# A change to a kernel

A Trainium2 kernel in raw Bass. Each change is traced through the code before it is run; then its result is given, and at the end why.

## The inputs

From the reference program:

~~~python
kernel_name = 'mk_xattn_seq_d4_seqx_r8_3c2079'
~~~

The reference program's inputs, by name, type and shape:

~~~text
x: float32 [8, 128, 256]
ctx_2048: float32 [8, 128, 256]
mask_Bx1xSxS2_ff0: float32 [8, 1, 128, 128]
mask_1x1xSxS2_fc1: float32 [1, 1, 128, 128]
mask_Bx1xSxS2_ff1: float32 [8, 1, 128, 128]
L0_xattn_Wqkv0: float32 [3072, 128]
L0_xattn_Wqkv1: float32 [3072, 128]
L0_xattn_Winj0: float32 [3072, 128]
L0_xattn_Winj1: float32 [3072, 128]
L0_xattn_Wo: float32 [128, 1024]
L0_xattn_bo: float32 [128]
L0_xattn_r_w_bias: float32 [16, 64]
L1_xattn_Wq: float32 [256, 256]
L1_xattn_bq: float32 [256]
L1_xattn_Wk: float32 [256, 64]
L1_xattn_bk: float32 [64]
L1_xattn_Wv: float32 [256, 64]
L1_xattn_bv: float32 [64]
L1_xattn_Wo: float32 [256, 256]
L1_xattn_bo: float32 [256]
L1_xattn_gamma: float32 [256]
L1_xattn_beta: float32 [256]
L2_xattn_ln1_scale: float32 [256]
L2_xattn_ln1_offset: float32 [256]
L2_xattn_wq1: float32 [256, 2048]
L2_xattn_bq1: float32 [2048]
L2_xattn_wk1: float32 [256, 2048]
L2_xattn_bk1: float32 [2048]
L2_xattn_wv1: float32 [256, 2048]
L2_xattn_bv1: float32 [2048]
L2_xattn_wo1: float32 [2048, 256]
L2_xattn_bo1: float32 [256]
L2_xattn_bias_k1: float32 [1, 1, 16, 128]
L2_xattn_bias_v1: float32 [1, 1, 16, 128]
L2_xattn_ln2_scale: float32 [256]
L2_xattn_ln2_offset: float32 [256]
L2_xattn_wq2: float32 [256, 2048]
L2_xattn_bq2: float32 [2048]
L2_xattn_wk2: float32 [256, 2048]
L2_xattn_bk2: float32 [2048]
L2_xattn_wv2: float32 [256, 2048]
L2_xattn_bv2: float32 [2048]
L2_xattn_wo2: float32 [2048, 256]
L2_xattn_bo2: float32 [256]
L2_xattn_bias_k2: float32 [1, 1, 16, 128]
L2_xattn_bias_v2: float32 [1, 1, 16, 128]
L2_xattn_ln_mlp_scale: float32 [256]
L2_xattn_ln_mlp_offset: float32 [256]
L2_xattn_w_fc1: float32 [256, 1024]
L2_xattn_b_fc1: float32 [1024]
L2_xattn_w_fc2: float32 [1024, 256]
L2_xattn_b_fc2: float32 [256]
L3_xattn_ln1_s: float32 [256]
L3_xattn_ln1_b: float32 [256]
L3_xattn_w_qkv: float32 [256, 768]
L3_xattn_b_qkv: float32 [768]
L3_xattn_w_ao: float32 [256, 256]
L3_xattn_b_ao: float32 [256]
L3_xattn_ln2_s: float32 [256]
L3_xattn_ln2_b: float32 [256]
L3_xattn_w_q: float32 [256, 256]
L3_xattn_b_q: float32 [256]
L3_xattn_w_kv: float32 [256, 512]
L3_xattn_b_kv: float32 [512]
L3_xattn_w_co: float32 [256, 256]
L3_xattn_b_co: float32 [256]
L3_xattn_ln3_s: float32 [256]
L3_xattn_ln3_b: float32 [256]
L3_xattn_w1: float32 [256, 1024]
L3_xattn_b1: float32 [1024]
L3_xattn_w2: float32 [1024, 256]
L3_xattn_b2: float32 [256]
~~~

## The kernel

This version passes the check below. Parts that the changes do not touch are left out, as marked.

~~~python
from contextlib import ExitStack
import numpy as np
import concourse.bass as bass
from concourse import mybir
F32 = mybir.dt.float32
F32R = mybir.dt.float32r
ALU = mybir.AluOpType
ACT = mybir.ActivationFunctionType
AX = mybir.AxisListType
P = 128
B = 8
D = 256
KC = D // P
T = B * P
NPAIR = 8
# ... lines 16 to 18 left out
COLS = {}
# ... lines 20 to 28 left out
class Shared:
    def __init__(self, nc, ctx, ins):
        self.nc, self.ctx, self.ins = nc, ctx, ins
        self.shared = {}
        def sb(name, shape, dtype=F32):
            return ctx.enter_context(nc.sbuf_tensor(name, shape, dtype))
        with nc.sbuf_tensor("big", [P, 8192], F32) as big:
            self.big = big
        self.split = sb("split_sources", [P, 2, 2, KC, T], F32R)
        self.wS = sb("split_pair_weights", [P, 2, 3 * KC * D], F32R)
        self.x = sb("x_residual", [P, B, D])
        self.hT = sb("hT", [P, KC, T])
        self.cT = sb("ctxT", [P, KC, T])
        self.qT = sb("qT", [P, 2 * T])
        self.kT = sb("kT", [P, 2 * B * (P + 1)])
# ... lines 44 to 50 left out
        self.wA = sb("weights_a", [P, 2048])
        self.wB = sb("weights_b", [P, 2 * D + 2])
# ... lines 53 to 55 left out
        self.rows = sb("bias_rows", [P, len(ROWS), D])
        self.bv = sb("value_bias_rows", [P, 2, D])
# ... lines 58 to 71 left out
    def row(self, name):
        return self.rows[:, ROWS.index(name), :]
    def col(self, name):
        at, n = COLS[name]
        return self.cols[:, at:at + n]
# ... lines 77 to 85 left out
    def sem(self, name):
        return self.ctx.enter_context(self.nc.semaphore(name))
class Count:
    def __init__(self, sem, base):
        self.sem, self.base = sem, base
def wait(e, count, value):
    if isinstance(count, Count):
        e.wait_ge(count.sem, count.base + value)
    else:
        e.wait_ge(count, value)
class Ring:
    def __init__(self, kinds, depth):
        self.kinds, self.depth = kinds, depth
# ... lines 99 to 106 left out
class Layer0:
    SCALE = 64 ** -0.5
    PACK = 12 * P + 1
    def __init__(self, g):
# ... lines 111 to 113 left out
        self.w_loaded = s("l0_pair_weights_loaded")
        self.wo_loaded = s("l0_wo_loaded")
        self.consts_set = s("l0_key_zeros_set")
        self.s_full = s("l0_s_bank_full")
        self.s_free = s("l0_s_bank_free")
        self.v_full = s("l0_values_in_bank")
        self.v_ready = s("l0_values_ready")
# ... lines 121 to 125 left out
        self.acc_done = s("l0_acc_units_done")
# ... lines 127 to 147 left out
        self.wo = g.wB[:, 0:P]
# ... lines 149 to 151 left out
        self.bo = g.col("l0_bo")
        self.eps = g.eps[:, 0:1]
    def sp(self, e):
        g, ins = self.g, self.g.ins
        e.dma_start(self.z, ins["x_dbl"].rearrange("p (b l) -> p b l", b=B)).then_inc(self.loaded, 16)
        e.dma_start(g.wA[:, 0:self.PACK], ins["l0_w"][0]).then_inc(self.w_loaded, 16)
        e.dma_start(self.u, ins["ctx_dbl"].rearrange("p (b l) -> p b l", b=B)).then_inc(self.loaded, 16)
        e.dma_start(g.consts[:, :], ins["consts"]).then_inc(self.loaded, 16)
        e.dma_start(g.cols[:, :], ins["cols"]).then_inc(self.loaded, 16)
        e.dma_start(self.wo, ins["l0_wo"][0]).then_inc(self.wo_loaded, 16)
        e.dma_start(g.cT[:, :, :], ins["ctxT"]).then_inc(self.loaded, 16)
        e.dma_start(g.rows[:, :, :].rearrange("p r n -> p (r n)"),
                    ins["rows"].broadcast_to([P, len(ROWS) * D])).then_inc(self.loaded, 16)
        def pair(p):
            e.wait_ge(self.v_ready, 8 * p)
            e.wait_ge(self.s_free, 24 * p - 16)
            e.dma_start(g.wA[:, 0:self.PACK], self.at(ins["l0_w"], p)).then_inc(self.w_loaded, 16)
            e.wait_ge(self.acc_done, 8 * p)
            e.dma_start(self.wo, self.at(ins["l0_wo"], p)).then_inc(self.wo_loaded, 16)
        with e.Fori(1, NPAIR) as p:
            pair(p)
    @staticmethod
    def at(array, p):
        return array[bass.ds(p, 1)].rearrange("a p n -> (a p) n")
    def pe(self, e):
# ... lines 177 to 183 left out
        def project_qk(p):
            e.wait_ge(self.w_loaded, 16 * (p + 1))
            n = 0
            for q in range(2):
                for chunk in range(2):
                    for half in range(2):
# ... lines 190 to 194 left out
                        mm.then_inc(self.s_full, 1)
                        n += 1
        def project_v(b, p):
            if b >= 2:
                e.wait_ge(self.v_ready, 8 * p + b - 1)
# ... lines 200 to 206 left out
        def scores(u, it, p):
# ... lines 208 to 210 left out
            e.matmul(bank[it][:, :], self.qT[:, u, it * P:it * P + P],
                     self.kz[:, u, :, :], start=True, stop=True).then_inc(self.s_full, 1)
        def transposes(u, jt, p):
            if jt == 0:
                e.wait_ge(self.norm0, 8 * p + u + 1)
                e.wait_ge(self.norm1, 8 * p + u + 1)
                if u == 0:
                    e.wait_ge(self.v_ready, 8 * p + 7)
# ... lines 219 to 227 left out
        def context(u, h, p):
            if h == 0:
                if u == 0:
                    e.wait_ge(self.v_ready, 8 * p + 8)
# ... lines 232 to 240 left out
        def output(u, p, first):
            e.wait_ge(self.ctx, 8 * p + u + 1)
            if u == 0:
                e.wait_ge(self.wo_loaded, 16 * (p + 1))
            e.matmul(g.acc[u // 2][:, (u % 2) * D:(u % 2) * D + D], self.wo, g.cx[:, u % 2, :],
                     start=first and u % 2 == 0, stop=True, skip_group_check=True)\
                .then_inc(self.acc_done, 1)
# ... lines 248 to 295 left out
    def act(self, e):
        g = self.g
        bank = g.pS
        def evacuate_qk(p):
            n = 0
            for q in range(2):
                for chunk in range(2):
                    for half in range(2):
                        e.wait_ge(self.s_full, 24 * p + n + 1)
# ... lines 305 to 313 left out
        def exps(u, it, p):
            e.wait_ge(self.nmax, 16 * p + 2 * u + it + 1)
            e.wait_ge(self.s_full, 24 * p + 8 + 2 * u + it + 1)
# ... lines 317 to 319 left out
            for h in range(2):
                i = e.activation(self.E[:, u % 4, it, h, :], bank[it][:, h * D:h * D + D], ACT.Exp,
                                 bias=self.st[:, 1, u % 4, it, h:h + 1], scale=self.SCALE,
# ... lines 323 to 355 left out
    def dve(self, e):
        g = self.g
        bank = g.pS
        def maxes(u, it, p):
            e.wait_ge(self.s_full, 24 * p + 8 + 2 * u + it + 1)
# ... lines 361 to 380 left out
        def evacuate_c(u, p):
            e.wait_ge(self.c_full, 8 * p + u + 1)
            if not (isinstance(p, int) and p == 0 and u < 2):
                e.wait_ge(self.acc_done, 8 * p + u - 1)
            e.tensor_copy(g.cx[:, u % 2, :], g.pC[:, 0:D]).then_inc(self.ctx, 1)
        def evacuate_v(b, p):
            e.wait_ge(self.v_full, 8 * p + b + 1)
            e.tensor_copy(g.v[:, b, :], (g.pT, g.pC)[b % 2][:, 0:D]).then_inc(self.v_ready, 1)
# ... lines 389 to 415 left out
        for c in range(4):
            e.wait_ge(self.acc_done, 8 * (NPAIR - 1) + 2 * c + 2)
# ... lines 418 to 433 left out
    def pool(self, e):
        g = self.g
        e.memset(self.kz[64:128, :, 0, :], 0.0).then_inc(self.consts_set, 1)
        e.wait_ge(self.consts_set, 1)
        e.memset(self.kz[0:64, :, 1, :], 0.0).then_inc(self.consts_set, 1)
        e.wait_ge(self.consts_set, 2)
        e.memset(self.eps, 1e-5).then_inc(self.consts_set, 1)
        e.wait_ge(self.consts_set, 3)
        e.memset(g.eps[:, 1:2], -0.5).then_inc(self.consts_set, 1)
        def pair(p):
            for u in range(B):
                e.wait_ge(self.rec, 16 * p + 2 * u + 1)
                e.tensor_tensor(self.E[:, u % 4, 0, :, :], self.E[:, u % 4, 0, :, :],
                                self.st[:, 3, u % 4, 0, :].unsqueeze(2).broadcast_to([P, 2, D]),
                                ALU.mult).then_inc(self.norm0, 1)
        pair(0)
        with e.Fori(1, NPAIR) as p:
            pair(p)
class NormT:
    def __init__(self, g, name, dst, x_ready, prev, norm=None, split=False):
        self.g, self.dst, self.x_ready, self.prev, self.norm = g, dst, x_ready, prev, norm
        self.split = split
        if split:
            (self.hi, self.lo) = g.counts("norm_t_split", high_ready=B, low_ready=B)
        (self.stats, self.aggr, self.veps, self.rstd, self.h, self.t_full, self.done) = g.counts(
            "norm_t" if norm else "plain_t", stats_ready=B, mean_var_ready=B, var_eps_ready=B, rstd_ready=B,
            normalised_ready=B, transposed_in_bank=B, transposed_ready=B)
        self.bn = g.st[:, 64:112].rearrange("p (b k) -> p b k", b=B)
        self.mv = g.st[:, 112:128].rearrange("p (b k) -> p b k", b=B)
        self.ve = g.st[:, 128:136]
        self.rs = g.st[:, 136:144]
        self.banks = [g.pT, g.pC]
    def sp(self, e):
        pass
    def dve(self, e):
# ... lines 469 to 471 left out
        for b in range(B + 3):
# ... lines 473 to 484 left out
            if 1 <= b <= B:
# ... lines 486 to 489 left out
                e.tensor_scalar(g.hn[:, c % 4, :], g.x[:, c, :], self.mv[:, c, 0:1],
                                self.rs[:, c:c + 1], ALU.subtract, ALU.mult).then_inc(self.h.sem, 1)
    def pool(self, e):
        g = self.g
        if not self.norm:
            return
        for b in range(B):
            wait(e, self.aggr, b + 1)
            e.tensor_scalar(self.ve[:, b:b + 1], self.mv[:, b, 1:2], 1e-5, None, ALU.add)\
                .then_inc(self.veps.sem, 1)
            wait(e, self.veps, b + 1)
            e.tensor_tensor(self.rs[:, b:b + 1], self.ve[:, b:b + 1], g.eps[:, 1:2], ALU.pow)\
                .then_inc(self.rstd.sem, 1)
            wait(e, self.rstd, b + 1)
    def pe(self, e):
        g = self.g
        for sem, value in self.prev:
            wait(e, sem, value)
        for b in range(B):
            if self.norm:
                wait(e, self.h, b + 1)
            else:
                wait(e, self.x_ready[0], self.x_ready[1](b))
            if b >= 2:
                wait(e, self.done, b - 1)
            for c in range(KC):
                src = g.hn[:, b % 4, c * P:c * P + P] if self.norm else g.x[:, b, c * P:c * P + P]
                mm = e.transpose(self.banks[b % 2][:, c * P:c * P + P], src, g.ident)
            mm.then_inc(self.t_full.sem, 1)
# ... lines 519 to 537 left out
    def read_x(self):
        return (self.h, B) if self.norm else (self.t_full, B)
    def drained(self):
        return [(self.done, B)] + ([(self.hi, B), (self.lo, B)] if self.split else [])
class SplitContext:
    def __init__(self, g, free):
        self.g, self.free = g, free
        self.hi, self.lo = g.sem("context_high_ready"), g.sem("context_low_ready")
    def sp(self, e):
        pass
    pe = pool = sp
    def act(self, e):
        g = self.g
        for sem, value in self.free:
            wait(e, sem, value)
        for c in range(KC):
            for half in range(2):
                ts = slice(half * HALF, half * HALF + HALF)
                e.activation(g.split[:, 0, 0, c, ts], g.cT[:, c, ts], ACT.Copy).then_inc(self.hi, 1)
    def dve(self, e):
        g = self.g
        for c in range(KC):
            for half in range(2):
                ts = slice(half * HALF, half * HALF + HALF)
                e.wait_ge(self.hi, 2 * c + half + 1)
                e.tensor_tensor(g.split[:, 0, 1, c, ts], g.cT[:, c, ts],
                                g.split[:, 0, 0, c, ts].bitcast(F32), ALU.subtract).then_inc(self.lo, 1)
    def drained(self):
        return [(self.lo, 4)]
class Project:
    def __init__(self, g, name, prev, w_loaded, q_src, kv_src, wq, wk, wv, bq, bk, bv, groups):
        self.g, self.prev, self.w_loaded = g, prev, w_loaded
        self.srcs, self.ws, self.bs = (q_src, kv_src), (wq, wk), (bq, bk)
        self.kv_src, self.wv, self.bv, self.groups = kv_src, wv, bv, groups
        (self.full, self.qk, self.vs, self.ones) = g.counts(
            "project", projection_in_bank=16, q_k_ready=8, v_ready=B, v_ones_set=2)
        self.qT = g.qT[:, :].rearrange("p (m t) -> p m t", m=2)
        self.kT = g.kT[:, 0:2 * T].rearrange("p (m t) -> p m t", m=2)
        self.vx = g.big[:, 4096:8192].rearrange("p (b g n) -> p b g n", b=B, g=4)
        self.banks = g.acc
    def sp(self, e):
        pass
    def pe(self, e):
        for sem, value in self.prev + self.w_loaded:
            wait(e, sem, value)
        n = 0
        for which in range(2):
            for m in range(2):
                for half in range(2):
                    if n >= 4:
                        wait(e, self.qk, n - 3)
# ... lines 589 to 596 left out
        for b in range(B):
            if b < 4:
                wait(e, self.qk, 5 + b)
# ... lines 600 to 605 left out
    def act(self, e):
        n = 0
        for which, dst in enumerate((self.qT, self.kT)):
            for m in range(2):
                for half in range(2):
                    wait(e, self.full, n + 1)
                    e.activation(dst[:, m, half * HALF:half * HALF + HALF], self.banks[n % 4][:, :],
                                 ACT.Identity, bias=self.bs[which][:, m:m + 1]).then_inc(self.qk.sem, 1)
# ... lines 614 to 623 left out
    def pool(self, e):
        for sem, value in self.prev:
            wait(e, sem, value)
        e.memset(self.vx[:, :, 0:self.groups, 64:65], 1.0).then_inc(self.ones.sem, 1)
        wait(e, self.ones, 1)
        e.memset(self.vx[:, :, 0:self.groups, 65:128], 0.0).then_inc(self.ones.sem, 1)
    def drained(self):
        return [(self.qk, 8), (self.vs, B), (self.ones, 2)]
class SmallHeads:
    def __init__(self, g, name, prev, hd, scale, multiply, masks_ready):
        self.g, self.prev, self.hd, self.scale, self.multiply = g, prev, hd, scale, multiply
# ... lines 635 to 649 left out
        self.kT = g.kT[:, 0:2 * T].rearrange("p (m t) -> p m t", m=2)
# ... lines 651 to 660 left out
    def sp(self, e):
        pass
# ... lines 663 to 665 left out
    def pool(self, e):
        for sem, value in self.prev + self.masks_ready:
            wait(e, sem, value)
        for n in range(self.N + 1):
            if n < self.N:
                b, _, m, h = self.unit(n)
                if n >= 3:
                    wait(e, self.s_full, n - 2)
                e.tensor_tensor(self.km[:, n % 3], self.kT[:, m, b * P:b * P + P].unsqueeze(1)
                                .broadcast_to([P, 4, P]),
                                self.heads[:, h:h + 4].unsqueeze(2).broadcast_to([P, 4, P]),
                                ALU.mult).then_inc(self.keys.sem, 1)
            if self.multiply and n >= 1:
                k = n - 1
                b = self.unit(k)[0]
                wait(e, self.scaled, k + 1)
                e.tensor_tensor(self.sm[:, k % 4], self.sm[:, k % 4], self.amask(b), ALU.subtract)\
                    .then_inc(self.masked.sem, 1)
# ... lines 684 to 689 left out
    def pe(self, e):
        g = self.g
        for sem, value in self.prev:
            wait(e, sem, value)
        for s in range(self.N + 4):
            if s < self.N:
# ... lines 696 to 700 left out
                e.matmul(self.bS[n % 2][:, :], self.qT[:, m, b * P:b * P + P], self.km[:, n % 3],
                         start=True, stop=True).then_inc(self.s_full.sem, 1)
# ... lines 703 to 721 left out
    def act(self, e):
        for s in range(self.N + 2):
# ... lines 724 to 729 left out
            if n < self.N:
# ... lines 731 to 733 left out
                for j in range(4):
                    i = e.activation(self.E[:, n % 4, j, :], self.sm[:, n % 4, j, :], ACT.Exp,
                                     bias=self.mn[:, n % 4, j:j + 1], scale=-1.0)
                i.then_inc(self.exp.sem, 1)
    def dve(self, e):
        g, hd = self.g, self.hd
        for sem, value in self.masks_ready:
            wait(e, sem, value)
        for s in range(self.N + 5):
            n = s
            if n < self.N:
                b = self.unit(n)[0]
                wait(e, self.s_full, n + 1)
# ... lines 747 to 759 left out
            if n >= 0:
# ... lines 761 to 767 left out
                step, first = (P, hd * gr) if hd == 8 else (P + hd, 0)
# ... lines 769 to 773 left out
    def drained(self):
        return [(self.done, self.N), (self.pt, self.N)]
class OutProject:
    def __init__(self, g, name, prev, heads, wo, bo, x_read, w_loaded):
        self.g, self.prev, self.heads, self.wo, self.bo = g, prev, heads, wo, bo
        self.x_read, self.w_loaded = x_read, w_loaded
        (self.xb, self.t_full, self.cx, self.o_full, self.x) = g.counts(
            "out_project", x_plus_bias_ready=B, transposed_in_bank=B, contextT_ready=B,
            output_in_bank=B, x_ready=B)
        self.bT = [g.acc[2], g.acc[3]]
        self.bO = [g.pS[0], g.pS[1]]
    def sp(self, e):
        pass
    def pool(self, e):
        pass
    def add_bias(self, e):
        wait(e, *self.x_read)
# ... lines 791 to 793 left out
    def pe(self, e):
        g = self.g
        for sem, value in self.prev + self.w_loaded:
            wait(e, sem, value)
        for s in range(B + 1):
            if s < B:
                b = s
                if b >= 2:
                    wait(e, self.cx, b - 1)
                for c in range(KC):
                    mm = e.transpose(self.bT[b % 2][:, c * P:c * P + P], g.v[:, b, c * P:c * P + P],
                                     g.ident)
                mm.then_inc(self.t_full.sem, 1)
            b = s - 1
            if b >= 0:
                wait(e, self.cx, b + 1)
                if b >= 2:
                    wait(e, self.x, b - 1)
                for c in range(KC):
                    mm = e.matmul(self.bO[b % 2][:, 0:D], g.cx[:, b % 2, c * P:c * P + P],
                                  self.wo[:, c, :], start=c == 0, stop=c == KC - 1)
                mm.then_inc(self.o_full.sem, 1)
# ... lines 816 to 829 left out
    def drained(self):
        return [(self.x, B), (self.cx, B)]
class NormRows:
    def __init__(self, g, name, x_ready, eps, gamma, beta):
        self.g, self.x_ready, self.eps, self.gamma, self.beta = g, x_ready, eps, gamma, beta
        (self.stats, self.aggr, self.veps, self.rstd, self.h, self.scaled, self.x) = g.counts(
            "norm_rows", stats_ready=B, mean_var_ready=B, var_eps_ready=B, rstd_ready=B,
            normalised_ready=B, scaled_ready=B, x_ready=B)
        self.bn = g.st[:, 64:112].rearrange("p (b k) -> p b k", b=B)
        self.mv = g.st[:, 112:128].rearrange("p (b k) -> p b k", b=B)
        self.ve = g.st[:, 128:136]
        self.rs = g.st[:, 136:144]
    def sp(self, e):
        pass
    pe = act = sp
    def dve(self, e):
        g = self.g
        for b in range(B + 1):
# ... lines 848 to 852 left out
            if b >= 1:
                c = b - 1
                wait(e, self.rstd, c + 1)
                e.tensor_scalar(g.x[:, c, :], g.x[:, c, :], self.mv[:, c, 0:1],
                                self.rs[:, c:c + 1], ALU.subtract, ALU.mult).then_inc(self.h.sem, 1)
    def pool(self, e):
        g = self.g
        for b in range(B):
            wait(e, self.aggr, b + 1)
            e.tensor_scalar(self.ve[:, b:b + 1], self.mv[:, b, 1:2], self.eps, None, ALU.add)\
                .then_inc(self.veps.sem, 1)
            wait(e, self.veps, b + 1)
            e.tensor_tensor(self.rs[:, b:b + 1], self.ve[:, b:b + 1], g.eps[:, 1:2], ALU.pow)\
                .then_inc(self.rstd.sem, 1)
            wait(e, self.h, b + 1)
            e.tensor_tensor(g.x[:, b, :], g.x[:, b, :], self.gamma, ALU.mult).then_inc(self.scaled.sem, 1)
            wait(e, self.scaled, b + 1)
            e.tensor_tensor(g.x[:, b, :], g.x[:, b, :], self.beta, ALU.add).then_inc(self.x.sem, 1)
            wait(e, self.x, b + 1)
class Mlp:
    def __init__(self, g, name, prev, func, b1, b2, x_read, ins_names, w_free):
        self.g, self.prev, self.func, self.b1, self.b2, self.x_read = g, prev, func, b1, b2, x_read
        self.ins_names, self.w_free = ins_names, w_free
        (self.w_loaded, self.xb, self.f_full, self.gelu, self.o_full, self.x) = g.counts(
            "mlp", weights_loaded=32, x_plus_bias_ready=B, hidden_in_bank=16,
            gelu_ready=16, output_in_bank=B, x_ready=B)
        self.gT = g.big[:, :].rearrange("p (f t) -> p f t", f=8)
        self.bO = [g.pS[0], g.pS[1], g.pT, g.pC]
    def sp(self, e):
        pass
    def load(self, e):
        g = self.g
        for sem, value in self.w_free:
            wait(e, sem, value)
        e.dma_start(g.w1[:, :, :], g.ins[self.ins_names[0]]).then_inc(self.w_loaded.sem, 16)
        e.dma_start(g.w2[:, :, :], g.ins[self.ins_names[1]]).then_inc(self.w_loaded.sem, 16)
    def pool(self, e):
        wait(e, *self.x_read)
        for b in range(B):
            e.tensor_tensor(self.g.x[:, b, :], self.g.x[:, b, :], self.b2, ALU.add)\
                .then_inc(self.xb.sem, 1)
    def pe(self, e):
        g = self.g
        for sem, value in self.prev:
            wait(e, sem, value)
        wait(e, self.w_loaded, 32)
        n = 0
        for half in range(2):
            for f in range(8):
                if n >= 4:
                    wait(e, self.gelu, n - 3)
                for c in range(KC):
                    mm = e.matmul(g.acc[n % 4][:, :], g.w1[:, c, f * P:f * P + P],
                                  g.hT[:, c, half * HALF:half * HALF + HALF],
                                  start=c == 0, stop=c == KC - 1)
# ... lines 908 to 917 left out
    def act(self, e):
        n = 0
        for half in range(2):
            for f in range(8):
                wait(e, self.f_full, n + 1)
                e.activation(self.gT[:, f, half * HALF:half * HALF + HALF], self.g.acc[n % 4][:, :],
                             self.func, bias=self.b1[:, f:f + 1]).then_inc(self.gelu.sem, 1)
                n += 1
    def dve(self, e):
        g = self.g
        for b in range(B):
            wait(e, self.xb, b + 1)
            wait(e, self.o_full, b + 1)
            e.tensor_tensor(g.x[:, b, :], self.bO[b % 4][:, 0:D], g.x[:, b, :], ALU.add)\
                .then_inc(self.x.sem, 1)
    def drained(self):
        return [(self.x, B), (self.gelu, 16)]
PARTS = [(c, left, right) for c in range(KC) for left, right in ((0, 0), (0, 1), (1, 0))]
# ... lines 936 to 944 stand in the diff
         self.w_hi, self.w_lo) = g.counts(
            "cross", pair_weights_loaded=16 * NPAIR, value_rows_loaded=16 * NPAIR,
            wo_loaded=16 * NPAIR, value_bias_ready=NPAIR, learnt_key_ready=2 * NPAIR,
            x_plus_bias_ready=B, s_bank_full=16 * NPAIR, s_bank_free_by_act=16 * NPAIR, values_in_bank=8 * NPAIR,
            values_ready=8 * NPAIR, t_bank_full=8 * NPAIR, probsT_ready=8 * NPAIR,
            c_bank_full=8 * NPAIR, ctx_ready=8 * NPAIR, acc_units_done=8 * NPAIR,
            max_ready=8 * NPAIR, negmax_ready=8 * NPAIR, recip_ready=8 * NPAIR,
            probs_normalised=8 * NPAIR, x_ready=B, weights_high_ready=NPAIR,
            weights_low_ready=2 * NPAIR)
        self.w = g.wS[:, :, :].rearrange("p k (q c n) -> p k q c n", q=3, c=KC)
        self.bias = g.wA[:, 3 * KC * D:self.PACK]
        self.wo = g.wB[:, 0:2 * D].rearrange("p (h n) -> p h n", h=2)
        self.bias_v = g.wB[:, 2 * D:2 * D + 2]
        self.qT = g.qT[:, :].rearrange("p (h t) -> p h t", h=2)
        self.kT = g.kT[:, :].rearrange("p (h b t) -> p h b t", h=2, b=B)
        self.E = g.E[:, :, 0:2 * (P + 1)].rearrange("p n (h t) -> p n h t", h=2)
        self.PT = g.PT[:, :, 0:D].rearrange("p n (h t) -> p n h t", h=2)
        self.st = g.st[:, 192:224].rearrange("p (k n h) -> p k n h", k=4, n=4)
        self.ring = Ring(["act"] * 16, 2)
    def sp(self, e):
        g, ins, at = self.g, self.g.ins, Layer0.at
        w, rows, wo = (ins[f"{k}{self.layer}"] for k in ("l2_w_", "l2_bv_", "l2_wo_"))
        def first(a):
            return a[0:1].rearrange("a p n -> (a p) n")
        for sem, value in self.w_free:
            wait(e, sem, value)
# ... lines 971 to 976 stand in the diff
            e.dma_start(g.wA[:, 0:self.PACK], at(w, p)).then_inc(self.w_loaded.sem, 16)
            e.dma_start(bv, rows[bass.ds(p, 1)].broadcast_to([P, 2 * D])).then_inc(self.bv_loaded.sem, 16)
            wait(e, self.acc_done, 8 * p)
            e.dma_start(g.wB[:, :], at(wo, p)).then_inc(self.wo_loaded.sem, 16)
    def pe(self, e):
        g = self.g
        bank = g.pS
        def claim(n, p):
            need = self.ring.before(n, p)
            if need is not None:
                wait(e, self.s_free, need[1])
        def project_qk(p):
            wait(e, self.w_lo, 2 * p + 1)
            n = 0
            for q in range(2):
                for h in range(2):
                    for half in range(2):
                        claim(n, p)
                        for i, (c, kw, ks) in enumerate(PARTS):
                            mm = e.matmul(bank[n % 2][:, :], self.w[:, kw, q, c, h * P:h * P + P],
                                          g.split[:, 1 - q, ks, c, half * HALF:half * HALF + HALF],
                                          start=i == 0, stop=i == len(PARTS) - 1)
                        mm.then_inc(self.s_full.sem, 1)
                        n += 1
        def project_v(b, p):
            if b >= 2:
                wait(e, self.v_ready, 8 * p + b - 1)
            elif not (isinstance(p, int) and p == 0):
                wait(e, (self.pt, self.ctx)[b], 8 * p)
            if b == 0:
                wait(e, self.w_lo, 2 * p + 2)
            for i, (c, kw, ks) in enumerate(PARTS):
                mm = e.matmul((g.pT, g.pC)[b % 2][:, 0:D], g.split[:, 0, ks, c, b * P:b * P + P],
                              self.w[:, kw, 2, c, :], start=i == 0, stop=i == len(PARTS) - 1)
            mm.then_inc(self.v_full.sem, 1)
        def scores(u, p):
            claim(8 + u, p)
            if u == 0:
                wait(e, self.s_free, 16 * p + 8)
                wait(e, self.bk, 2 * p + 2)
            for h in range(2):
                mm = e.matmul(bank[u % 2][:, h * (P + 1):(h + 1) * (P + 1)],
                              self.qT[:, h, u * P:u * P + P], self.kT[:, h, u, :],
                              start=True, stop=True)
            mm.then_inc(self.s_full.sem, 1)
        def transposes(u, p):
            wait(e, self.norm, 8 * p + u + 1)
            if u == 0:
                wait(e, self.v_ready, 8 * p + 7)
            if not (isinstance(p, int) and p == 0 and u == 0):
# ... lines 1027 to 1030 left out
        def context(u, p):
            wait(e, self.pt, 8 * p + u + 1)
            if u == 0:
                wait(e, self.v_ready, 8 * p + 8)
            if not (isinstance(p, int) and p == 0 and u == 0):
# ... lines 1036 to 1040 left out
        def output(u, p, first):
            wait(e, self.ctx, 8 * p + u + 1)
            if u == 0:
                wait(e, self.wo_loaded, 16 * (p + 1))
            for h in range(2):
                mm = e.matmul(g.acc[u // 2][:, (u % 2) * D:(u % 2) * D + D],
                              g.cx[:, u % 2, h * P:h * P + P], self.wo[:, h, :],
                              start=first and h == 0 and u % 2 == 0, stop=True,
                              skip_group_check=True)
            mm.then_inc(self.acc_done.sem, 1)
        def steps(slots, p, first):
            for s in slots:
# ... lines 1053 to 1061 left out
                if 0 <= s - 4 < B:
                    output(s - 4, p, first)
        for sem, value in self.prev:
            wait(e, sem, value)
# ... lines 1066 to 1069 left out
        def pair(p, first):
            steps(range(B, B + 1), p - 1, first)
            project_qk(p)
            steps(range(B + 1, B + 4), p - 1, first)
# ... lines 1074 to 1080 left out
    def act(self, e):
        g = self.g
        bank = g.pS
        def evacuate_qk(p):
            n = 0
            for q in range(2):
                for h in range(2):
                    for half in range(2):
                        wait(e, self.s_full, 16 * p + n + 1)
                        bias = self.bias[:, 2 * q + h:2 * q + h + 1]
                        if q == 0:
                            i = e.activation(self.qT[:, h, half * HALF:half * HALF + HALF],
                                             bank[n % 2][:, :], ACT.Identity, bias=bias)
                        else:
                            i = e.activation(self.kT[:, h, 4 * half:4 * half + 4, 0:P],
                                             bank[n % 2][:, :].rearrange("p (b t) -> p b t", b=4),
                                             ACT.Identity, bias=bias)
                        i.then_inc(self.s_free.sem, 1)
                        n += 1
        def exps(u, p):
            wait(e, self.nmax, 8 * p + u + 1)
            if not isinstance(p, int) or p > 0 or u >= 4:
                wait(e, self.t_full, 8 * p + u - 3)
                wait(e, self.norm, 8 * p + u - 3)
            for h in range(2):
                i = e.activation(self.E[:, u % 4, h, :], bank[u % 2][:, h * (P + 1):(h + 1) * (P + 1)],
                                 ACT.Exp, bias=self.st[:, 1, u % 4, h:h + 1], scale=self.SCALE,
# ... lines 1108 to 1127 left out
    def dve(self, e):
        g = self.g
        bank = g.pS
        bias_v = self.bias_v.unsqueeze(2).broadcast_to([P, 2, P])
        def evacuate_v(b, p):
            if b == 0:
                wait(e, self.bvx, p + 1)
                wait(e, self.bk, 2 * p + 2)
            wait(e, self.v_full, 8 * p + b + 1)
            e.tensor_tensor(g.v[:, b, :], (g.pT, g.pC)[b % 2][:, 0:D], g.bv[:, 0, :], ALU.add)\
                .then_inc(self.v_ready.sem, 1)
        def maxes(u, p):
            wait(e, self.s_full, 16 * p + 8 + u + 1)
# ... lines 1141 to 1145 left out
        def normalise(u, p):
# ... lines 1147 to 1149 left out
            e.tensor_tensor(self.E[:, u % 4, :, 0:P], self.E[:, u % 4, :, 0:P],
                            self.st[:, 3, u % 4, :].unsqueeze(2).broadcast_to([P, 2, P]),
                            ALU.mult).then_inc(self.norm.sem, 1)
        def evacuate_c(u, p):
            wait(e, self.c_full, 8 * p + u + 1)
            if u == 0:
                wait(e, self.wo_loaded, 16 * (p + 1))
            if not (isinstance(p, int) and p == 0 and u < 2):
                wait(e, self.acc_done, 8 * p + u - 1)
# ... lines 1159 to 1171 left out
                if 0 <= s - 3 < B:
                    evacuate_c(s - 3, p)
        def pair(p):
            for b in range(4):
                evacuate_v(b, p)
            steps(range(B), p)
        pair(0)
        with e.Fori(1, NPAIR) as p:
            steps(range(B, B + 4), p - 1)
            pair(p)
        steps(range(B, B + 4), NPAIR - 1)
        for b in range(B):
            wait(e, self.xb, b + 1)
            wait(e, self.acc_done, 8 * (NPAIR - 1) + 2 * (b // 2) + 2)
            e.tensor_tensor(g.x[:, b, :], g.acc[b // 2][:, (b % 2) * D:(b % 2) * D + D],
# ... lines 1187 to 1218 stand in the diff
    done = g.sem("stored")
    for b in range(B):
        wait(e, ready, base[b])
        e.dma_start(g.out[b], g.x[:, b, :]).then_inc(done, 16)
    e.wait_ge(done, 16 * B)
def build_program(nc, ins, out, stop=None):
    with ExitStack() as ctx:
        g = Shared(nc, ctx, ins)
        g.out = out
        stages, last = plan(g, stop)
        block = ctx.enter_context(nc.Block())
        @block.sync
        def _(e):
            for s in stages:
                s.sp(e)
            store(g, e, *last)
        @block.tensor
        def _(e):
            for s in stages:
                s.pe(e)
        @block.scalar
        def _(e):
            for s in stages:
                s.act(e)
        @block.vector
        def _(e):
            for s in stages:
                s.dve(e)
        @block.gpsimd
        def _(e):
            for s in stages:
                s.pool(e)
class Loads:
    def __init__(self, g, name, loads, free=()):
        self.g, self.loads, self.free = g, loads, free
        self.sem = g.sem(f"{name}_loaded")
    def sp(self, e):
        for sem, value in self.free:
            wait(e, sem, value)
        for dst, src in self.loads:
            e.dma_start(dst, src).then_inc(self.sem, 16)
    def pe(self, e):
        pass
# ... lines 1262 to 1264 left out
class AdditiveMask:
    def __init__(self, g, name, loaded, free):
        self.g, self.loaded, self.free = g, loaded, free
        self.sem = g.sem(f"{name}_amask_ready")
    def pool(self, e):
        for sem, value in self.loaded + self.free:
            wait(e, sem, value)
        e.tensor_scalar(self.g.amask[:, :, :], self.g.mask[:, :, :], -1.0, 10000.0, ALU.add, ALU.mult)\
            .then_inc(self.sem, 1)
    def pe(self, e):
        pass
    act = dve = sp = pe
    def done(self):
        return [(self.sem, 1)]
def plan(g, stop):
    ins, col, row = g.ins, g.col, g.row
    by_batch = lambda sem: (sem, lambda b: b + 1)
    w1 = g.w1[:, :, :].rearrange("p c n -> p (c n)")
    l1_loads = Loads(g, "l1", [(w1[:, 0:1792], ins["l1_w"]), (g.mask[:, :, :], ins["mask0"])])
    l0 = Layer0(g)
    stages = [l1_loads, l0]
    x_l0 = (l0.x_done, lambda b: 2 * (b // 2) + 2)
    l0_end = [(l0.x_done, 8), (l0.f_sd, 4)]
    if stop and stop[0] == "0":
        return stages, (x_l0[0], [x_l0[1](b) for b in range(B)])
    wq, wk = (w1[:, i:i + 512].rearrange("p (c n) -> p c n", c=KC) for i in (0, 512))
    wv = w1[:, 1024:1280].rearrange("p (c n) -> p c n", c=KC)
    wo = w1[:, 1280:1792].rearrange("p (c n) -> p c n", c=KC)
    t1 = NormT(g, "transpose_l1", g.hT, x_l0, l0_end)
    p1 = Project(g, "l1_p", t1.drained(), l1_loads.done(), g.hT, g.cT, wq, wk, wv, col("l1_bq"),
                 col("l1_bk"), row("l1_bv"), 1)
    a1 = SmallHeads(g, "l1_a", p1.drained(), 8, 8 ** -0.5, False, l1_loads.done())
# ... lines 1297 to 1319 stand in the diff
    wc = g.wC[:, :]
    s_loads = Loads(g, "l3_self", [(wa, ins["l3_self"])], [(a3.acc_done, 64)])
    c_loads = Loads(g, "l3_cross", [(wc, ins["l3_cross"])])
    am1 = AdditiveMask(g, "l3_self", masks.done(), [])
    three = lambda w, n: w[:, 0:KC * n].rearrange("p (c n) -> p c n", c=KC)
    wqkv, wao = three(wa, 3 * D), wa[:, 1536:2048].rearrange("p (c n) -> p c n", c=KC)
    wq3, wkv3 = three(wc, D), wc[:, 512:1536].rearrange("p (c n) -> p c n", c=KC)
    wco = wc[:, 1536:2048].rearrange("p (c n) -> p c n", c=KC)
    t5 = NormT(g, "l3_t1", g.hT, by_batch(m2.x), m2.drained(), (col("l3_ln1_s"), col("l3_ln1_b")))
    p5 = Project(g, "l3_p1", t5.drained(), s_loads.done(), g.hT, g.hT, wqkv[:, :, 0:D],
                 wqkv[:, :, D:2 * D], wqkv[:, :, 2 * D:3 * D], col("l3_bq"), col("l3_bk"),
                 row("l3_bv"), 4)
    a5 = SmallHeads(g, "l3_a1", p5.drained(), 16, 0.25, True, masks.done() + am1.done())
    a5.one_mask = True
    o5 = OutProject(g, "l3_o1", a5.drained(), 16, wao, row("l3_b_ao"), t5.read_x(), [])
    masks2 = Loads(g, "l3_masks2", [(g.mask[:, :, :], ins["mask2"])], a5.drained())
    am2 = AdditiveMask(g, "l3_cross", masks2.done(), a5.drained())
    t6 = NormT(g, "l3_t2", g.hT, by_batch(o5.x), o5.drained(), (col("l3_ln2_s"), col("l3_ln2_b")))
    p6 = Project(g, "l3_p2", t6.drained(), c_loads.done(), g.hT, g.cT, wq3, wkv3[:, :, 0:D],
                 wkv3[:, :, D:2 * D], col("l3_bq2"), col("l3_bk2"), row("l3_bv2"), 4)
    a6 = SmallHeads(g, "l3_a2", p6.drained(), 16, 0.25, True, masks2.done() + am2.done())
    o6 = OutProject(g, "l3_o2", a6.drained(), 16, wco, row("l3_b_co"), t6.read_x(), [])
    t7 = NormT(g, "l3_t3", g.hT, by_batch(o6.x), o6.drained(), (col("l3_ln3_s"), col("l3_ln3_b")))
    m3 = Mlp(g, "l3_m", t7.drained(), ACT.Gelu_apprx_tanh, col("l3_b1"), row("l3_b2"), t7.read_x(),
             ("l3_w1", "l3_w2"), [(m2.x, B)])
    stages += [s_loads, c_loads, MlpLoads(m3), am1, t5, p5, BiasAhead(o5), a5, o5, masks2, am2, t6, p6,
               BiasAhead(o6), a6, o6, t7, m3]
    return stages, (m3.x, list(range(1, B + 1)))
class BiasAhead:
    def __init__(self, stage):
# ... lines 1350 to 1355 stand in the diff
class MlpLoads:
    def __init__(self, mlp):
        self.mlp = mlp
    def sp(self, e):
        self.mlp.load(e)
    def pe(self, e):
        pass
    act = dve = pool = pe
def layout(a):
    f = {k: np.asarray(v) for k, v in a.items()}
    c = np.ascontiguousarray
    out = {}
    out["x_dbl"] = c(f["x"].transpose(1, 0, 2).reshape(P, B * D))
    out["ctx_dbl"] = c(f["ctx_2048"].transpose(1, 0, 2).reshape(P, B * D))
    out["ctxT"] = c(f["ctx_2048"].reshape(T, KC, P).transpose(2, 1, 0))
    w = np.stack([f["L0_xattn_Wqkv0"], f["L0_xattn_Winj0"], f["L0_xattn_Wqkv1"], f["L0_xattn_Winj1"]])
    w = w.reshape(4, 3, NPAIR, P, P).transpose(2, 4, 1, 0, 3).reshape(NPAIR, P, 12 * P)
    rwb = f["L0_xattn_r_w_bias"].reshape(NPAIR, P, 1)
# ... lines 1374 to 1377 left out
    wk = np.broadcast_to(f["L1_xattn_Wk"].reshape(D, 8, 1, 8), (D, 8, 4, 8)).reshape(D, D)
    bk = np.broadcast_to(f["L1_xattn_bk"].reshape(8, 1, 8), (8, 4, 8)).reshape(D)
# ... lines 1380 to 1382 left out
    w, wo, rows = [], [], []
    for i in "12":
        n = lambda name: f[f"L2_xattn_{name}{i}"]
        m = np.stack([n("wq"), n("wk"), n("wv")]).reshape(3, KC, P, NPAIR, D)
        m = m.transpose(3, 2, 0, 1, 4).reshape(NPAIR, P, 3 * KC * D)
        bias = np.stack([n(k).reshape(NPAIR, 2, P) for k in ("bq", "bk", "bias_k")])
        w.append(np.concatenate([m, bias.transpose(1, 3, 0, 2).reshape(NPAIR, P, 6)], axis=2))
        m = n("wo").reshape(NPAIR, 2, P, D).transpose(0, 2, 1, 3).reshape(NPAIR, P, 2 * D)
        wo.append(np.concatenate([m, n("bias_v").reshape(NPAIR, 2, P).transpose(0, 2, 1)], axis=2))
        rows.append(np.stack([n("bv").reshape(NPAIR, D), n("bias_v").reshape(NPAIR, D)], axis=1)
                    .reshape(NPAIR, 2 * D))
    for i in range(2):
        out[f"l2_w_{i}"], out[f"l2_wo_{i}"], out[f"l2_bv_{i}"] = c(w[i]), c(wo[i]), c(rows[i])
# ... lines 1396 to 1405 left out
    rows = {"l1_bv": np.concatenate([f["L1_xattn_bv"], np.zeros(D - 64, np.float32)]),
            "l3_bv": b_qkv[2 * D:], "l3_bv2": b_kv[D:]}
    cols = {"l1_bk": bk, "l3_bq": b_qkv[0:D], "l3_bk": b_qkv[D:2 * D], "l3_bq2": f["L3_xattn_b_q"],
            "l3_bk2": b_kv[0:D]}
    named = lambda name: f[name[0:2].upper() + "_xattn" + name[2:]]
    out["rows"] = c(np.concatenate([rows[n] if n in rows else named(n) for n in ROWS]).reshape(1, -1))
    out["cols"] = c(np.concatenate([(cols[n] if n in cols else named(n)).reshape(-1, P).T
                                    for n in COLS], axis=1))
    row = np.arange(P)[:, None]
    out["consts"] = np.concatenate([
        np.eye(P, dtype=np.float32), np.full((P, P), 1.0 / P, np.float32),
        (row // 8 == np.arange(16)[None, :]).astype(np.float32),
        (row // 16 == np.arange(8)[None, :]).astype(np.float32)], axis=1)
    return out
def kernel(**inputs):
# ... lines 1421 to 1424 left out
    ins = {k: nc.dram_tensor("in_" + k, a.shape, F32, kind="ExternalInput").ap() for k, a in arrays.items()}
    out = nc.dram_tensor("out", (B, P, D), F32, kind="ExternalOutput").ap()
    build_program(nc, ins, out)
    r = run_bass_kernel_spmd(nc, [{"in_" + k: a for k, a in arrays.items()}], core_ids=[0])
    return r.results[0]["out"]
~~~

## The check

Each version is built for the chip and then run in the instruction-level simulator with its race detector on. The run must end, and the outputs must be finite and agree with the reference within bounds. A version can fail by a data race, a semaphore race, a deadlock, NaN or inf, wrong values, a read of memory that it has not written, or a refusal by the build. The simulator fills memory that was never written with NaN and refuses most reads of bytes that still belong to an earlier tile.

## Change 1, to the kernel above

~~~diff
--- before.py
+++ after.py
@@ -936,9 +936,9 @@
 class CrossAttention:
     SCALE = 128 ** -0.5
     PACK = 3 * KC * D + 6
-    def __init__(self, g, name, layer, prev, x_read, bo, w_free):
+    def __init__(self, g, name, layer, prev, x_read, bo, w_free, wo_free):
         self.g, self.layer, self.prev, self.x_read, self.bo = g, layer, prev, x_read, bo
-        self.w_free = w_free
+        self.w_free, self.wo_free = w_free, wo_free
         (self.w_loaded, self.bv_loaded, self.wo_loaded, self.bvx, self.bk, self.xb,
          self.s_full, self.s_free, self.v_full, self.v_ready, self.t_full, self.pt, self.c_full,
          self.ctx, self.acc_done, self.max, self.nmax, self.rec, self.norm, self.x,
@@ -971,6 +971,8 @@
         bv = g.bv[:, :, :].rearrange("p k n -> p (k n)")
         e.dma_start(g.wA[:, 0:self.PACK], first(w)).then_inc(self.w_loaded.sem, 16)
         e.dma_start(bv, rows[0:1].broadcast_to([P, 2 * D])).then_inc(self.bv_loaded.sem, 16)
+        for sem, value in self.wo_free:
+            wait(e, sem, value)
         e.dma_start(g.wB[:, :], first(wo)).then_inc(self.wo_loaded.sem, 16)
         with e.Fori(1, NPAIR) as p:
             wait(e, self.v_ready, 8 * p)
@@ -1187,32 +1189,34 @@
                             g.x[:, b, :], ALU.add).then_inc(self.x.sem, 1)
     def pool(self, e):
         g = self.g
-        def prepare(p):
-            wait(e, self.w_loaded, 16 * (p + 1))
-            wait(e, self.bv_loaded, 16 * (p + 1))
-            e.tensor_tensor(g.bv[:, 0, :], g.bv[:, 0, :], g.bv[:, 1, :], ALU.subtract)\
-                .then_inc(self.bvx.sem, 1)
-            n = 3 * KC * D
-            e.tensor_copy(g.wS[:, 0, :], g.wA[:, 0:n]).then_inc(self.w_hi.sem, 1)
-            wait(e, self.w_hi, p + 1)
-            qk = 2 * KC * D
-            e.tensor_tensor(g.wS[:, 1, 0:qk], g.wA[:, 0:qk], g.wS[:, 0, 0:qk].bitcast(F32),
-                            ALU.subtract).then_inc(self.w_lo.sem, 1)
-            if not (isinstance(p, int) and p == 0):
-                wait(e, self.s_full, 16 * p)
-            e.tensor_tensor(g.wS[:, 1, qk:n], g.wA[:, qk:n], g.wS[:, 0, qk:n].bitcast(F32),
-                            ALU.subtract).then_inc(self.w_lo.sem, 1)
-            for h in range(2):
-                e.tensor_copy(self.kT[:, h, :, P], self.bias[:, 4 + h:5 + h].broadcast_to([P, B]))\
-                    .then_inc(self.bk.sem, 1)
         for sem, value in self.prev:
             wait(e, sem, value)
-        prepare(0)
+        self.learnt_keys(e)
         wait(e, *self.x_read)
         for b in range(B):
             e.tensor_tensor(g.x[:, b, :], g.x[:, b, :], self.bo, ALU.add).then_inc(self.xb.sem, 1)
         with e.Fori(1, NPAIR) as p:
-            prepare(p)
+            self.prepare(e, p)
+            self.learnt_keys(e)
+    def prepare(self, e, p):
+        g = self.g
+        wait(e, self.w_loaded, 16 * (p + 1))
+        wait(e, self.bv_loaded, 16 * (p + 1))
+        e.tensor_tensor(g.bv[:, 0, :], g.bv[:, 0, :], g.bv[:, 1, :], ALU.subtract)\
+            .then_inc(self.bvx.sem, 1)
+        n, qk = 3 * KC * D, 2 * KC * D
+        e.tensor_copy(g.wS[:, 0, :], g.wA[:, 0:n]).then_inc(self.w_hi.sem, 1)
+        wait(e, self.w_hi, p + 1)
+        e.tensor_tensor(g.wS[:, 1, 0:qk], g.wA[:, 0:qk], g.wS[:, 0, 0:qk].bitcast(F32),
+                        ALU.subtract).then_inc(self.w_lo.sem, 1)
+        if not (isinstance(p, int) and p == 0):
+            wait(e, self.s_full, 16 * p)
+        e.tensor_tensor(g.wS[:, 1, qk:n], g.wA[:, qk:n], g.wS[:, 0, qk:n].bitcast(F32),
+                        ALU.subtract).then_inc(self.w_lo.sem, 1)
+    def learnt_keys(self, e):
+        for h in range(2):
+            e.tensor_copy(self.kT[:, h, :, P], self.bias[:, 4 + h:5 + h].broadcast_to([P, B]))\
+                .then_inc(self.bk.sem, 1)
     def drained(self):
         return [(self.x, B)]
 def store(g, e, ready, base):
@@ -1297,23 +1301,23 @@
     o1 = OutProject(g, "l1_o", a1.drained(), 8, wo, row("l1_bo"), t1.read_x(), [])
     n1 = NormRows(g, "l1_n", by_batch(o1.x), 1e-6, row("l1_gamma"), row("l1_beta"))
     split = SplitContext(g, [(l0.acc_done, 64), (l0.f_x, 4)])
-    stages += [t1, split, p1, BiasAhead(o1), a1, o1, n1]
+    t2 = NormT(g, "l2_t1", g.hT, by_batch(n1.x), o1.drained(), (col("l2_ln1_scale"), col("l2_ln1_offset")),
+               True)
+    a2 = CrossAttention(g, "l2_a1", 0, t2.drained() + split.drained(), t2.read_x(), row("l2_bo1"),
+                        [(l0.acc_done, 64)], [])
+    stages += [t1, split, FirstPair(a2), p1, BiasAhead(o1), a1, o1, n1]
     if stop and stop[0] == "1":
         return stages, (n1.x, list(range(1, B + 1)))
     masks = Loads(g, "l3_masks", [(g.mask[:, 0, :], ins["mask1"])], a1.drained())
-    t2 = NormT(g, "l2_t1", g.hT, by_batch(n1.x), o1.drained(), (col("l2_ln1_scale"), col("l2_ln1_offset")),
-               True)
-    a2 = CrossAttention(g, "l2_a1", 0, t2.drained() + split.drained(), t2.read_x(), row("l2_bo1"),
-                        [(l0.acc_done, 64)])
     t3 = NormT(g, "l2_t2", g.hT, by_batch(a2.x), a2.drained(), (col("l2_ln2_scale"), col("l2_ln2_offset")),
                True)
     a3 = CrossAttention(g, "l2_a2", 1, t3.drained(), t3.read_x(), row("l2_bo2"),
-                        [(a2.acc_done, 64)])
+                        [(a2.v_ready, 64)], [(a2.acc_done, 64)])
     t4 = NormT(g, "l2_t3", g.hT, by_batch(a3.x), a3.drained(),
                (col("l2_ln_mlp_scale"), col("l2_ln_mlp_offset")))
     m2 = Mlp(g, "l2_m", t4.drained(), ACT.Gelu, col("l2_b_fc1"), row("l2_b_fc2"), t4.read_x(),
              ("l2_w1", "l2_w2"), o1.drained())
-    stages += [masks, t2, MlpLoads(m2), a2, t3, a3, t4, m2]
+    stages += [masks, t2, MlpLoads(m2), a2, FirstPair(a3), t3, a3, t4, m2]
     if stop and stop[0] == "2":
         return stages, (m2.x, list(range(1, B + 1)))
     wa = g.wA[:, :]
@@ -1350,6 +1354,14 @@
         self.stage = stage
     def pool(self, e):
         self.stage.add_bias(e)
+    def pe(self, e):
+        pass
+    act = dve = sp = pe
+class FirstPair:
+    def __init__(self, stage):
+        self.stage = stage
+    def pool(self, e):
+        self.stage.prepare(e, 0)
     def pe(self, e):
         pass
     act = dve = sp = pe
~~~

### Trace

1. The hunks in order.
 - `CrossAttention.__init__` takes a further `wo_free` list; nothing on the chip changes.
 - `CrossAttention.sp` waits on `wo_free` between the first `bv` load and the first `g.wB` load. Semaphores touched: `acc_done` for the second instance, none for the first (`[]`).
 - `CrossAttention.pool` loses its nested `prepare`. It becomes a method `prepare(e, p)` touching `g.bv`, `g.wS`, `g.wA`, with `bvx`, `w_hi`, `w_lo`, plus a method `learnt_keys(e)` touching `kT[..., P]` and `bk`. The first `prepare(0)` leaves this stage and no longer follows the `self.prev` waits.
 - `plan` builds `t2` and `a2` earlier, puts `FirstPair(a2)` between `split` and `p1`, puts `FirstPair(a3)` between `a2` and `t3`, and changes `a3`'s `w_free` to `a2.v_ready` 64 with `wo_free` `a2.acc_done` 64.
 - `FirstPair` is a new class: its `pool` runs `prepare(e, 0)`, its other engines pass.

2. Construction. `t2` uses `n1.x` and `o1.drained()`, and `n1` and `o1` are both built above it. `a2` uses `t2`, `split` and `l0`, all built already. `FirstPair` is a module class and resolves when `plan` runs. Between the old and the new place of `t2` and `a2` only `BiasAhead(o1)`, which takes no semaphore, and `masks` were built, the latter a `Loads` that uses `g.sem` and takes no `g.counts` range, so `a2` is still the first user of the "cross" counts. Both constructor calls give the new argument. No new operand form appears: the Pool instructions are the same ones, on SBUF tensors only. Nothing here stops the build.

3. Order of each queue. `build_program` walks `stages` for every engine, so each engine's stream is one in-order list. After the change the list begins `l1_loads, l0, t1, split, FirstPair(a2), p1, BiasAhead(o1), a1, o1, n1, masks, t2, MlpLoads(m2), a2, FirstPair(a3), t3, ...`.
 Pool stream: `l1_loads` and `l0`; `t1` returns at once (`if not self.norm: return`, and `t1` is built without `norm`); `split` passes (`pe = pool = sp`); then `FirstPair(a2).prepare(0)`; then `p1.pool`, the bias, `a1.pool` and the rest.
 SP stream: the loads of `l1_loads` and `l0`; nothing from `t1`, `split`, `FirstPair`, `p1`, `BiasAhead`, `a1`, `o1` and `n1`; then `masks.sp`, `MlpLoads(m2).sp`, and only then `a2.sp`.

4. First Pool wait of the moved block: `wait(e, self.w_loaded, 16 * (p + 1))` with p = 0, so 16 above `a2`'s base. Which instruction raises it? The printed increments are the two `e.dma_start(g.wA[:, 0:self.PACK], ...).then_inc(self.w_loaded.sem, 16)` lines in `CrossAttention.sp`. For `a2` the first one follows `w_free`, `(l0.acc_done, 64)`. That value by itself is reachable: Layer0 makes 8 pairs x 8 outputs = 64, and its Pool part, `pair(0)` then the `Fori`, lies ahead of `FirstPair` in the Pool stream. So `w_free` is no obstacle. The remaining question is whether SP can get as far as `a2.sp`.

5. What stands before `a2.sp` on SP. `masks = Loads(g, "l3_masks", [(g.mask[:, 0, :], ins["mask1"])], a1.drained())`, and `Loads.sp` says `for sem, value in self.free: wait(e, sem, value)` before its `dma_start`. So SP stops at `a1.done` >= N and `a1.pt` >= N. After it, `MlpLoads(m2)` calls `load`, which waits on `w_free = o1.drained()`, that is `o1.x` 8 and `o1.cx` 8. Both lie in stages past `a1`. Hence `a2`'s weight DMA is issued only after the whole of `a1` and `o1`.

6. Can `a1` finish while Pool waits in `FirstPair(a2)`? `a1` is `SmallHeads(g, "l1_a", p1.drained(), ...)`, and `Project.drained` returns `[(self.qk, 8), (self.vs, B), (self.ones, 2)]`. `SmallHeads.pe` opens with `for sem, value in self.prev: wait(e, sem, value)`, so PE needs `ones` at 2. The two increments of `ones` are the memsets in `Project.pool`: `self.vx[:, :, 0:self.groups, 64:65]` and `[..., 65:128]`. `p1` is the first `Project`, so no other one can have raised it. `p1.pool` is behind `FirstPair(a2)` on Pool.
 Pool does not pass a waiting instruction: the Trainium skill's GPSIMD material gives one instruction broadcast from one sequencer, and its TensorE page lists the queue as strict FIFO. The blocked `wait_ge` therefore keeps both memsets from issuing, and `ones` stays at 0.

7. Hand run with numbers.
 - Pool: finishes Layer0 pair 7, then waits for `a2.w_loaded` >= 16; value 0.
 - SP: has issued Layer0's pair 7 loads, then waits at `masks.sp` for `a1.done` and `a1.pt` at N; both 0.
 - PE: runs `t1` and `p1` (its printed waits are `prev`, `w_loaded`, `qk`), then waits in `a1.pe` for `ones` 2; value 0.
 - DVE: drains `split` and the values of `p1`, then in `a1.dve` waits `self.s_full, n + 1` with n = 0; PE has issued no score, so 0.
 - ACT: finishes `p1`; its waits in `a1` are partly left out, but it can be fed only by scores that never come.
 The ring closes: Pool on SP, SP on DVE and the other engines of `a1`, those on PE, PE on Pool. Nothing outside it raises any of the four values.

8. Could the left-out lines break the ring? Lines 696-700 and 703-721 belong to later work of `a1.pe`, after the printed `prev` wait. The increments of `done` and `pt` are not printed, but DVE waits for `s_full` in its first trip and the `s_full` increment stands on the printed matmul of PE. Apart from `ones`, `a1.pool` writes `self.km`, which that matmul reads, and it too is behind `FirstPair`. Both routes lead back to Pool.

9. The old order, for comparison of that one wait: `prepare(0)` stood in `a2.pool`, after `p1.pool`, `a1.pool` and the `self.prev` waits. By then Pool had given `a1` everything it needs, SP could pass `masks`, and 16 arrived.

10. Remaining places, briefly. `FirstPair(a3)` sits after `a2` on Pool and before `t3`. SP issues `a3`'s first load after `a2.sp` and `t3.sp` (empty), with `w_free` `a2.v_ready` 64; evacuations on DVE raise that and need only `a2`'s own Pool work, already issued. So this one has no ring. `learnt_keys` reads `wA` columns after `prepare`, and its new distance from pair 0's `w_loaded` wait keeps Pool order. For `a3`, the early reload of `wA` is held by `a2.v_ready` 64; pair 7's `evacuate_v` waits `bk` `2 * p + 2` and `v_full`, so the bias copies and split reads of `wA` precede it. The reload of `wB` is held by `acc_done` 64.

11. Weighing. The cycle of steps 4 to 8 is met on every schedule, before any new access to `wA`, `wS` or `bv` takes place, since Pool never issues the first instruction of `prepare`. Layer0, `t1`, `split` and `p1` ahead of it are unaltered on the other engines, so no earlier failure is in view. The forecast is that the run stops making progress during layer 1 with Pool at `a2.w_loaded`, SP at the `masks` wait and PE at `ones`, reported as a deadlock.

Verdict before the run: it deadlocks (chance of passing: 3 in 100).

### Result

The version deadlocked.

~~~text
DeadlockException: Deadlock detected!
simulate(): machine quiescent with 49 timeline(s) still parked — deadlock:
  core 0 I-10426: parked on SemWait { wait: SyncWait { sync_type: semaphore, id: 174, ant_name: Some("cross_pair_weights_loaded"), wait_mode: sem_ge_imm, wait_value: Some(16), wait_reg: None }, receive_overhead_ns: 8 }
  core 0 I-1169: parked on SemWait { wait: SyncWait { sync_type: semaphore, id: 138, ant_name: Some("project_v_ready"), wait_mode: sem_ge_imm, wait_value: Some(1), wait_reg: None }, receive_overhead_ns: 29 }
  core 0 I-5758: parked on SemWait { wait: SyncWait { sync_type: semaphore, id: 144, ant_name: Some("small_heads_min_ready"), wait_mode: sem_ge_imm, wait_value: Some(1), wait_reg: None }, receive_overhead_ns: 8 }
[cut]
~~~

## Trying a fix

Steps 4 to 7 found this fault: the parked wait on `cross_pair_weights_loaded` for 16 is Pool in `FirstPair(a2)`. Its load must precede the `masks` wait on SP, so `FirstPair` takes the first loads too. The other parked waits shown follow; the message is cut.

~~~diff
--- before.py
+++ after.py
@@ -962,6 +962,6 @@
         self.st = g.st[:, 192:224].rearrange("p (k n h) -> p k n h", k=4, n=4)
         self.ring = Ring(["act"] * 16, 2)
-    def sp(self, e):
-        g, ins, at = self.g, self.g.ins, Layer0.at
+    def load_first(self, e):
+        g, ins = self.g, self.g.ins
         w, rows, wo = (ins[f"{k}{self.layer}"] for k in ("l2_w_", "l2_bv_", "l2_wo_"))
         def first(a):
@@ -975,4 +975,8 @@
             wait(e, sem, value)
         e.dma_start(g.wB[:, :], first(wo)).then_inc(self.wo_loaded.sem, 16)
+    def sp(self, e):
+        g, ins, at = self.g, self.g.ins, Layer0.at
+        w, rows, wo = (ins[f"{k}{self.layer}"] for k in ("l2_w_", "l2_bv_", "l2_wo_"))
+        bv = g.bv[:, :, :].rearrange("p k n -> p (k n)")
         with e.Fori(1, NPAIR) as p:
             wait(e, self.v_ready, 8 * p)
@@ -1363,7 +1367,9 @@
     def pool(self, e):
         self.stage.prepare(e, 0)
+    def sp(self, e):
+        self.stage.load_first(e)
     def pe(self, e):
         pass
-    act = dve = sp = pe
+    act = dve = pe
 class MlpLoads:
     def __init__(self, mlp):
~~~

SP now issues the first `a2` loads after `l0.acc_done` 64 and before `masks`, so Pool receives 16 without any layer 1 work. Pair counts stay the same, and for `a3` the SP order is unchanged. The new risk is that `wA`, `wB`, `bv` and `wS` are filled during layer 1; a left-out view over one of them would race. The printed stages use `w1` and `big` there, so a pass is expected. Chance of passing: 83 in 100.

The patched version passed the check.

The run confirms that loads issued by `FirstPair.sp` end the stall, and that the early fill of `wA`, `wB`, `bv` and `wS` passes the check; it was not run on a chip. Some lines of layer 1 are left out, so that none of them touches these buffers rests on the passing run and not on the printed code. The patch cures the fault and keeps the early preparation of both instances. Placing `t2` and `a2` ahead of `masks` and `MlpLoads(m2)` in `stages` would be another place, but would hold those loads behind `a2.sp`.

## Why change 1 failed

The rule comes from the code: `build_program` walks `stages` into one in-order stream per engine, so the producer of a moved wait must stand ahead of everything in its own stream that depends on work behind that wait. Before the change, Pool's order protected these lines: `prepare(0)` followed all of layer 1's Pool work. A chip would hang too: the Trainium skill's page on debugging hangs lists unsatisfiable semaphore waits as a cause. Not run on a chip.

The trace in hindsight. The forecast of a deadlock was right. Steps 4 to 6 decided it: Pool waits for 16, SP issues that DMA only after `a1` and `o1`, and `a1` needs the memsets behind Pool's wait. Step 7 is false in "PE: runs `t1` and `p1`" and, for DVE, in "the values of `p1`". The message has a wait for `project_v_ready` at 1, while `p1.drained()` asks for B = 8, so no value evacuation of `p1` had completed. PE likely parks within `p1`, and in any case it stands short of the wait "in `a1.pe` for `ones` 2"; step 11 repeats this in "PE at `ones`". DVE's place "in `a1.dve`" is likely false as well, if DVE makes those evacuations. Step 7 went by the printed waits and passed over left-out lines of `Project`. Its "those on PE, PE on Pool" is then likely false too: the ring would pass through `p1`, with PE waiting for a value evacuation that itself waits for Pool. The links from Pool to SP and from SP to `a1` stand. Step 10's placement of `FirstPair(a3)` was not reached by the failing run; the patched version keeps it and passed.

To carry over. When a stage's work on one engine is moved earlier in in-order streams, find, for each wait moved with it, the instruction on the other engine that raises it, and check that nothing ahead of that instruction depends, directly or through other engines, on work now behind the moved wait.
